# A change to a kernel

A Trainium2 kernel in raw Bass. Each change is traced through the code before it is run; then its result is given, and at the end why.

## The inputs

From the reference program:

~~~python
kernel_name = 'mk_gnn_resnorm_d2_gnn_r16_3ba587'
~~~

The reference program's inputs, by name, type and shape:

~~~text
x: float32 [625, 512]
src: int32 [20625]
dst: int32 [20625]
edge_type_2: int32 [20625]
L0_gnn_W: float32 [512, 512]
L0_gnn_b: float32 [512]
L0_gnn_gamma: float32 [512]
L0_gnn_beta: float32 [512]
L1_gnn_basis1: float32 [30, 512, 512]
L1_gnn_att1: float32 [2, 30]
L1_gnn_gate_w1: float32 [2, 512, 1]
L1_gnn_root1: float32 [512, 512]
L1_gnn_bias1: float32 [512]
L1_gnn_basis2: float32 [30, 512, 512]
L1_gnn_att2: float32 [2, 30]
L1_gnn_gate_w2: float32 [2, 512, 1]
L1_gnn_root2: float32 [512, 512]
L1_gnn_bias2: float32 [512]
~~~

## The kernel

This version passes the check below. Parts that the changes do not touch are left out, as marked.

~~~python
import itertools
from contextlib import ExitStack
import numpy as np
import concourse.bass as bass
from concourse import mybir
F32 = mybir.dt.float32
F32R = mybir.dt.float32r
F16 = mybir.dt.float16
BF16 = mybir.dt.bfloat16
U16 = mybir.dt.uint16
I32 = mybir.dt.int32
ALU = mybir.AluOpType
ACT = mybir.ActivationFunctionType
AX = mybir.AxisListType
P = 128
N = 625
D = 512
E = 20625
NB = 30
R = 2
PC = 125
NC = N // PC
KC = D // P
N2 = N + 1
HALF = ((0, 320), (320, N2 - 320))
T = -(-E // P)
G = 6
NG = T // G
SG = 3
NW = T // SG
W = 16
WIN = R * W
BW = N - 1 + W
ROWS = T // 2
MAXW = -(-N // W)
V_GATE, V_BIAS1, V_B, V_GAMMA, V_BETA, NV = 0, 2 * R, 2 * R + 1, 2 * R + 2, 2 * R + 3, 2 * R + 4
assert T == NG * G and T == 2 * ROWS and G == 2 * SG
KB = 16
MB = D // KB
CH = 8
SUB = 4
# ... lines 42 to 50 stand in the diff
SWAPPED = [i ^ 1 for i in range(32)]
def gnn_block(nc, x, src, dst, etype, W0, b0, gamma, beta,
              basis1, att1, gate1, root1, bias1, basis2, att2, gate2, root2, bias2, out):
    ctx = ExitStack()
    def sem(name):
        return ctx.enter_context(nc.semaphore(name))
    def sb(name, shape, dt, scope=ctx):
        return scope.enter_context(nc.sbuf_tensor(name, shape, dt))
    def share(*phases):
        def length(tensors):
            return sum(int(np.prod(shape[1:])) * (2 if dt in (F16, BF16, U16) else 4) for _, shape, dt in tensors)
        made = {}
        for i, tensors in enumerate(phases):
            scope = ctx if i == len(phases) - 1 else ExitStack()
            for name, shape, dt in tensors:
                made[name] = sb(name, shape, dt, scope)
            if scope is ctx:
                rest = max(map(length, phases)) - length(tensors)
                if rest:
                    sb(f"after_{name}", [P, -(-rest // 4)], F32)
            else:
                scope.close()
        return made
    with ctx:
        reg_r = share([("basis_ring", [P, RING, SUB, D], F32)], [("res", [PC, NC, D], F32)])
# ... lines 76 to 87 stand in the diff
                      [("BB", [PC, NC * R * N + 6], F32R)])
        w0_raw, xw, rows_i, vec_rows, BB = (reg_b[n] for n in ("w0_raw", "xw", "rows_i", "vec_rows", "BB"))
        reg_x = share([("B", [PC, NC, R, BW], U16), ("edgeT", [P, 3, T], F32), ("key", [P, T], F32),
                       ("key2", [P, T], F32), ("base_b", [P, NW], F32), ("beyond", [P, T], F32),
                       ("vec_rows_q", [NV, D], F32)],
                      [("hlT", [P, 2, KC, N2], F32R)])
        B, edgeT, key, key2, base_b, beyond, vec_rows_q, hlT = (
            reg_x[n] for n in ("B", "edgeT", "key", "key2", "base_b", "beyond", "vec_rows_q", "hlT"))
        reg_z = share([("xT_full", [P, KC, N2], F32)],
# ... lines 97 to 105 left out
        reg_q = share([("w0T_full", [P, KC, D], F32)],
                      [("w0T_lo", [P, KC, D], F32R), ("w0T_hi", [P, KC, D], F32R)], [("hf", [P, KC, N], F32)],
                      [("r1T", [P, KC, N], F32)], [("root2_raw", [P, KC, D], F32)],
# ... lines 109 to 112 left out
        reg_e = share([("rows_f", [ROWS, 3, 2, P], F32)], [("tile_f", [1, T], F32), ("tile_i", [1, T], I32)],
# ... lines 114 to 118 left out
        iota_f = sb("iota_f", [P, KEYS], F16)
        ones_r = sb("ones_r", [PC, P], F32R)
        ones_f = sb("ones_f", [P, P], F32)
        mm = sb("mm", [ROWS, 2, 2], F32)
        gmm = sb("gmm", [1, 4, NW], F32)
        base_i = sb("base_i", [1, NW], I32)
# ... lines 125 to 130 left out
        S = sb("S", [P, 2, 2, SUB, KB, R], F32)
# ... lines 132 to 156 left out
        w_half, w_merged, w_both = sem("w_half"), sem("w_merged"), sem("w_both")
        w_hi, w_lo = sem("w_hi"), sem("w_lo")
# ... lines 159 to 164 left out
        free_act, free_dve = sem("free_act"), sem("free_dve")
        vchain = sem("vchain")
        achain = sem("achain")
# ... lines 168 to 175 stand in the diff
        xw_ready = sem("xw_ready")
        at_ready, dinv_ready = sem("at_ready"), sem("dinv_ready")
        z_hi, z_ready = sem("z_hi"), sem("z_ready")
# ... lines 179 to 200 left out
        turned = [("xT", 0), ("xT", 1)] + [("w0T", k) for k in range(KC)] + [("xT", c) for c in range(2, NC)]
        use("att", "dve")
        for name in turned:
            use(name, "dve")
        for c in range(NC):
            use(("xw", c), "act")
# ... lines 207 to 242 left out
        def bank(name):
            return psM[:, uses[name] % 4, :]
        def wait_full(eng, name):
            eng.wait_ge(main_full, uses[name] + 1)
        def release(ins, name, by):
            assert releaser[uses[name]] == by
            ins.then_inc(free_act if by == "act" else free_dve, 1)
# ... lines 250 to 262 left out
        def bases(q):
            first = min(BG * q, NB - BG)
            return slice(first, first + BG)
        def own(q):
            return BG * q - bases(q).start
        def turned_parts(i):
            what, c = turned[i]
            n = slice(c * PC, (c + 1) * PC)
            if what == "xT":
                return xT_hi[:, :, n], xT_lo[:, :, n], bank(turned[i])[:, 0:KC * PC].rearrange("p (k n) -> p k n", k=KC)
            return w0T_hi[:, c, :], w0T_lo[:, c, :], bank(turned[i])
        def w_block(L, kc):
# ... lines 275 to 288 stand in the diff
                .then_inc(edges_in, 16)
            eng.dma_start(rows_i[whole:ROWS, a].rearrange("t h e -> t (h e)")[:, 0:E - whole * 2 * P],
                          v[whole * 2 * P:E].rearrange("(t e) -> t e", t=1)).then_inc(edges_in, 16)
        block = ctx.enter_context(nc.Block())
        @block.sync
        def _(sp):
# ... lines 295 to 299 left out
            def load(n):
                L, c, q = n // (CH * SUB), n // SUB % CH, n % SUB
# ... lines 302 to 306 left out
            for n in range(2 * CH * SUB):
                load(n)
                if n == RING - 1:
                    for row, vec in ((V_GATE, gate1[:, :, 0]), (V_GATE + R, gate2[:, :, 0]), (V_BIAS1, bias1.unsqueeze(0)),
                                     (V_B, b0.unsqueeze(0)), (V_GAMMA, gamma.unsqueeze(0)), (V_BETA, beta.unsqueeze(0))):
                        sp.dma_start(vec_rows[row:row + vec.shape[0], :], vec).then_inc(vec_in, 16)
# ... lines 313 to 318 left out
        def _(pool):
            chained = [0]
            def link(ins):
                chained[0] += 1
                ins.then_inc(pchain, 1)
                pool.wait_ge(pchain, chained[0])
            at = E % P
            for a, value in enumerate((-1, N - 1, 0)):
                nc.gpsimd.memset(rows_i[64:ROWS, a, 1, at:], value).then_inc(rows_set, 1)
# ... lines 328 to 331 left out
            nc.gpsimd.iota(iota_f[:], pattern=[[1, KEYS]], base=0, channel_multiplier=0,
                           allow_small_or_imprecise_dtypes=True).then_inc(consts, 1)
            nc.gpsimd.memset(mhalf[:], -0.5).then_inc(consts, 1)
            nc.gpsimd.memset(ones_f[:], 1.0).then_inc(consts, 1)
            nc.gpsimd.memset(BB[:, NC * R * N:].bitcast(F32), 0.0).then_inc(consts, 1)
# ... lines 337 to 339 left out
            def inverse_root(t, width, by=rstd_ready):
                nc.gpsimd.tensor_tensor(t, t, mhalf[0:t.shape[0], 0:width], ALU.pow).then_inc(by, 1)
# ... lines 342 to 344 left out
            for kc in range(KC):
                for j in range(JB):
                    pool.dma_start(root1_raw[32 * j:32 * j + 32, kc],
# ... lines 348 to 352 left out
            def root1_low(k):
                pool.wait_ge(root_hi, k + 1)
                nc.gpsimd.tensor_tensor(in_q(root1_lo[:, k]), natural(root1_raw[:, k]), in_q(root1_hi[:, k].bitcast(F32)),
# ... lines 356 to 372 left out
            pool.dma_start(bias2_b[:], bias2.unsqueeze(0).broadcast_to([PC, D])).then_inc(bias2_in, 16)
# ... lines 374 to 377 left out
        def _(pe):
# ... lines 379 to 385 left out
            def basis_part(n):
                cc, q = n // SUB, n % SUB
# ... lines 388 to 395 left out
                for j in range(JB):
                    m = nc.tensor.matmul(psW[32 * j:32 * j + 32, cc % 2, :],
                                         S[:, cc % 2, cc // CH, q].rearrange("p k r -> p (k r)"),
                                         ring[:, n % RING, j, :], start=(q == 0), stop=(q == SUB - 1))
                m.then_inc(basis_used, 1)
            parts_done = [0]
            def basis_upto(n):
# ... lines 403 to 409 stand in the diff
                wait_free(pe, ("edge", a))
                for h in range(2):
                    last[0] = nc.tensor.transpose(bank(("edge", a))[:, h * ROWS:(h + 1) * ROWS], rows_f[:, a, h, :],
# ... lines 413 to 415 left out
            for i, h in itertools.product(range(2), range(2)):
                last[0] = nc.tensor.transpose(bank("minmax")[0:1, i * T + h:(i + 1) * T:2], mm[:, i, h:h + 1],
                                              ident[0:ROWS, 0:ROWS])
            done()
            def turn(i):
                what, c = turned[i]
# ... lines 422 to 431 left out
            def xw_part(i):
                c, k = i // KC, i % KC
                n = slice(c * PC, (c + 1) * PC)
                pe.wait_ge(in_lo, 3 + k if c == 0 else 1 + KC + c)
                if k == 0:
                    wait_free(pe, ("xw", c))
                mm3(bank(("xw", c))[0:PC, :], xT_hi[:, k, n], xT_lo[:, k, n], w0T_hi[:, k], w0T_lo[:, k],
                    k == 0, k == KC - 1)
                if k == KC - 1:
                    done()
            pe.wait_ge(base_ready, 1)
            wait_free(pe, "base")
            last[0] = nc.tensor.matmul(bank("base")[:, 0:NW], ones_f[0:1, :], gmm[0:1, 0, :], start=True, stop=True)
            done()
            pe.wait_ge(att_in, 16 * 2)
            pe.wait_ge(spread_ready, SUB)
            wait_free(pe, "att")
            for q in range(SUB):
                last[0] = nc.tensor.matmul(bank("att")[:, 2 * R * q:2 * R * (q + 1)],
                                           spread[:, q * P:(q + 1) * P],
                                           att_t[:].rearrange("p l r -> p (l r)"), start=True, stop=True)
            done()
# ... lines 454 to 475 stand in the diff
                    with pe.Fori(0, T) as t:
                        pe.wait_ge(gen_ready, r * T + t + 1)
                        nc.tensor.matmul(psE[0:PC, 0, 0:KEYS], oh_src[:, 0, 0:PC], oh_key[:, 0, :],
                                         start=True, stop=True).then_inc(gen_used, 1)
            pe.wait_ge(vec_permuted, 1)
            wait_free(pe, "vec")
            for i, rows in enumerate((vec_rows_q, vec_rows)):
                for k in range(KC):
# ... lines 484 to 490 stand in the diff
                for c in range(NC):
                    last[0] = nc.tensor.matmul(bank("deg")[0:PC, 2 * c:2 * c + 2], AT[:, s, c * PC:(c + 1) * PC],
# ... lines 493 to 499 stand in the diff
                for c in range(c0, c1):
# ... lines 501 to 507 stand in the diff
                    for s in range(NC):
                        pe.wait_ge(z_ready, s + 1)
                        for i in range(2):
# ... lines 511 to 514 left out
                    for b in BB_STEPS[2 * f + h]:
                        wait_free(pe, ("bb", b))
                        o = bank(("bb", b)).bitcast(BF16)
                        for i, q in enumerate(range(4 * b, min(4 * b + 4, NC * R * NC))):
                            d, t, s = q // (R * NC), q // NC % R, q % NC
                            last[0] = nc.tensor.transpose(o[0:PC, i * P:i * P + PC],
# ... lines 521 to 528 stand in the diff
                for f in range(KC):
# ... lines 530 to 535 stand in the diff
                for k in range(KC):
                    last[0] = nc.tensor.transpose(bank(("x1T", c))[:, k * PC:(k + 1) * PC],
                                                  xs[:, c, k * P:(k + 1) * P], ident[0:PC, 0:PC])
# ... lines 539 to 545 stand in the diff
                for f in range(KC):
                    wait_free(pe, ("root1", f, h))
                    for k in range(KC):
                        mm3(bank(("root1", f, h))[:, 0:n], root1_hi[:, k, f * P:(f + 1) * P], root1_lo[:, k, f * P:(f + 1) * P],
                            hlT[:, 0, k, a:a + n], hlT[:, 1, k, a:a + n], k == 0, k == KC - 1)
# ... lines 551 to 557 stand in the diff
                for h, (a, n) in enumerate(HALF):
                    if L == 1:
                        pe.wait_ge(t_ready, NC + (h + 1) * KC)
# ... lines 561 to 568 left out
                pe.wait_ge(w_lo, R * KC * (L + 1))
                for c in range(NC):
                    n = slice(c * PC, (c + 1) * PC)
                    for r in range(R):
# ... lines 573 to 578 left out
                        if (c, r) == (0, 0):
                            pe.wait_ge(gate_rows_ready, 2 * (L + 1))
                            wait_free(pe, ("gate", L))
                            for d in range(NC):
                                last[0] = nc.tensor.matmul(bank(("gate", L))[0:PC, R * d:R * d + R],
                                                           gate_rows[:, d * PC:(d + 1) * PC], pair_sum[:],
# ... lines 585 to 591 stand in the diff
                    wait_free(pe, ("h", f, h))
                    for d in range(NC):
                        if f == 0 and h == 0:
                            pe.wait_ge(zg_ready, R * (d + 1))
                        for r in range(R):
                            at = (d * R + r) * N + a
                            for i in range(2):
                                last[0] = nc.tensor.matmul(bank(("h", f, h))[:, 0:n], zg[:, i, d, r, f * P:(f + 1) * P],
# ... lines 600 to 606 stand in the diff
                if c == 0:
                    pe.wait_ge(root_ready, KC + 1)
                n = slice(c * PC, (c + 1) * PC)
# ... lines 610 to 612 left out
                for d in range(NC):
                    if c == 0:
                        pe.wait_ge(zg_ready, R * NC + R * (d + 1))
                    for r in range(R):
                        at = (d * R + r) * N + c * PC
                        for i in range(2):
                            last[0] = nc.tensor.matmul(bank(("out", c))[0:PC, :], BB[:, at:at + PC], zg[:, i, d, r, :],
# ... lines 620 to 622 left out
        def _(act):
            act.wait_ge(rows_set, 3)
            edge_rows(act, 0, src)
            edge_rows(act, 2, etype)
            for L, a in enumerate((att1, att2)):
                act.dma_start(att_t[:, L, :], a.rearrange("r b -> b r"), allow_slow_non_contiguous=True) \
                    .then_inc(att_in, 16)
            chained = [0]
            def link(ins):
                chained[0] += 1
                ins.then_inc(achain, 1)
                act.wait_ge(achain, chained[0])
            def w_first(pp):
                act.wait_ge(basis_used, SUB * (2 * pp + 1))
                if pp:
                    act.wait_ge(w_merged, pp)
                for r in range(R):
                    nc.scalar.activation(half[:, r, :], psW[:, 0, :], ACT.Copy, scale=mask_h[:, r:r + 1]) \
                        .then_inc(w_half, 1)
            def w_high(pp):
                if pp == WBLK - 2:
                    act.wait_ge(adj_used, T)
                elif pp == WBLK - 1:
                    act.wait_ge(root_ready, KC)
                elif pp >= WBLK:
                    act.wait_ge(main_full, uses[("Z", 0, NC - 1, R - 1)] + 1)
                for r in range(R):
                    act.wait_ge(w_both, R * pp + r + 1)
                    hi, full = w_block(pp // KC, pp % KC)[:, r, 0, :], both[:, r, :]
# ... lines 652 to 667 stand in the diff
                .then_inc(b_zero, 1)
            def turned_high(i):
# ... lines 670 to 689 stand in the diff
            act.sem_inc(vec_ready, 1)
            act.wait_ge(free_act, releaser[:uses[("xw", NC - 1)] + 1].count("act"))
            act.wait_ge(dinv_ready, 1)
# ... lines 693 to 698 stand in the diff
                    wait_full(act, ("bb", b))
                    release(nc.scalar.activation(BB[:, 4 * b * PC:(4 * b + n) * PC].rearrange("p (b n) -> p b n", b=n),
# ... lines 701 to 707 stand in the diff
                    act.wait_ge(bn_ready, f)
                    nc.scalar.activation(hf[:, f - 1, :], hf[:, f - 1, :], ACT.Gelu, bias=bn[:, 1, f - 1:f],
                                         scale=bn[:, 0, f - 1:f]).then_inc(gelu_done, 1)
            act.wait_ge(root1_in, 16 * KC * JB)
            act.wait_ge(main_full, uses[("agg0", KC - 1, 1)] + 1)
            for k in range(KC):
                nc.scalar.activation(in_q(root1_hi[:, k]), natural(root1_raw[:, k]), ACT.Copy).then_inc(root_hi, 1)
            def x1_hi(c):
                wait_full(act, ("x1T", c))
                nc.scalar.activation(hlT[:, 0, :, c * PC:(c + 1) * PC],
                                     bank(("x1T", c))[:, 0:KC * PC].rearrange("p (k n) -> p k n", k=KC),
                                     ACT.Copy).then_inc(t_hi, 1)
            act.wait_ge(free_act, releaser[:uses[("bb", NBB - 1)] + 1].count("act"))
            for c in range(NC):
                act.wait_ge(rstd_ready, KC + 1 + c)
                nc.scalar.activation(xs[:, c, :], x_sum[:, c, :], ACT.Identity, bias=lnm[:, 1, c:c + 1],
                                     scale=lrs[:, c:c + 1]).then_inc(x1_ready, 1)
                if 0 < c <= EARLY:
                    x1_hi(c - 1)
            w_high(3)
            w_first(4)
            for h, (a, n) in enumerate(HALF):
                for f in range(KC):
                    wait_full(act, ("root1", f, h))
                    n = min(n, N - a)
                    release(nc.scalar.activation(r1T[:, f, a:a + n], bank(("root1", f, h))[:, 0:n], ACT.Identity,
                                                 bias=vecT[:, 0, f, V_BIAS1:V_BIAS1 + 1]), ("root1", f, h), "act")
                    if h == 0 and EARLY + f < NC:
                        x1_hi(EARLY + f)
                    if (h, f) == (1, 1):
                        w_high(4)
                        w_first(5)
            def gates_and_z(L):
                for h, (a, n) in enumerate(HALF):
                    wait_full(act, ("gate_rows", L, h))
                    ins = nc.scalar.activation(gate_rows[:, a:a + n], bank(("gate_rows", L, h))[0:2 * R, 0:n], ACT.Copy)
                    link(ins)
                    act.sem_inc(free_act, 1)
                    act.sem_inc(gate_rows_ready, 1)
# ... lines 747 to 750 left out
                act.sem_inc(free_act, 1)
                act.sem_inc(gate_ready, 1)
                for c in range(NC):
                    for r in range(R):
                        wait_full(act, ("Z", L, c, r))
                        nc.scalar.activation(zg[:, 0, c, r, :], bank(("Z", L, c, r))[0:PC, :], ACT.Copy,
                                             scale=gate[:, L, c, r:r + 1]).then_inc(zg_hi, 1)
                    if L == 0 and c == 2:
                        w_high(5)
                        w_first(6)
                    if L == 1 and c == 1:
                        act.wait_ge(root2_in, 16 * KC * JB)
                        nc.scalar.activation(root2_hi[:], root2_raw[:], ACT.Copy).then_inc(root_hi, 1)
            gates_and_z(0)
            for h, (a, n) in enumerate(HALF):
                n = min(n, N - a)
                for f in range(KC):
                    i = KC * h + f
                    act.wait_ge(h_sum, i + 1)
                    nc.scalar.activation(hlT[:, 0, f, a:a + n], r1T[:, f, a:a + n], ACT.Relu).then_inc(t_hi, 1)
                    if i == 2:
                        w_high(6)
                        w_first(7)
            w_high(7)
            gates_and_z(1)
        @block.vector
        def _(dve):
            chained = [0]
            def link(ins):
                chained[0] += 1
                ins.then_inc(vchain, 1)
                dve.wait_ge(vchain, chained[0])
# ... lines 783 to 785 left out
            v.tensor_copy(ones_r[:], ones_f[0:PC, :])
# ... lines 787 to 789 left out
            for q in range(SUB):
                v.tensor_copy(spread[:, q * P:(q + 1) * P].rearrange("p (b k) -> p b k", k=KB),
                              ident[0:NB, bases(q)].unsqueeze(2).broadcast_to([NB, BG, KB])).then_inc(spread_ready, 1)
            dve.wait_ge(edges_in, 16 * 6)
            link(v.tensor_copy(rows_f[:], rows_i[:]))
            dve.sem_inc(rows_ready, 1)
            for i, op in enumerate((ALU.min, ALU.max)):
                last = v.tensor_reduce(mm[:, i, :], rows_f[:, 1], AX.X, op)
            last.then_inc(minmax_ready, 1)
            for a in range(3):
                wait_full(dve, ("edge", a))
                to, ps = (ap.rearrange(how, h=2) for ap, how in ((edgeT[:, a, :], "p (t h) -> p h t"),
                                                                 (bank(("edge", a))[:, 0:T], "p (h t) -> p h t")))
                link(v.tensor_copy(to, ps) if a < 2 else
                     v.tensor_scalar(to, ps, 0.0, float(W), ALU.not_equal, ALU.mult))
                dve.sem_inc(free_dve, 1)
            wait_full(dve, "minmax")
            for i, op in enumerate((ALU.min, ALU.max)):
                last = v.tensor_reduce(gmm[0:1, i, :], bank("minmax")[0:1, i * T:(i + 1) * T]
                                       .rearrange("p (g t) -> p g t", t=SG), AX.X, op)
            link(last)
            dve.sem_inc(free_dve, 1)
            dve.sem_inc(base_ready, 1)
            chunk = beyond
            link(v.tensor_scalar(chunk[:], edgeT[:, 0, :], float(PC), None, ALU.is_ge))
            for c in range(2, NC):
                link(v.scalar_tensor_tensor(out=chunk[:], in0=edgeT[:, 0, :], scalar=float(c * PC), in1=chunk[:],
# ... lines 817 to 823 stand in the diff
            link(v.tensor_copy(base_b[:], bank("base")[:, 0:NW]))
            dve.sem_inc(free_dve, 1)
            link(v.tensor_tensor(key2[:].rearrange("p (g t) -> p g t", t=SG),
                                 edgeT[:, 1, :].rearrange("p (g t) -> p g t", t=SG),
                                 base_b[:].unsqueeze(2).broadcast_to([P, NW, SG]), ALU.subtract))
# ... lines 829 to 834 stand in the diff
                for i, r in itertools.product(range(2), range(R)):
                    for l in range(2):
                        last = v.tensor_tensor(S[:, i, l, :, :, r], mask_k[:].unsqueeze(1).broadcast_to([P, SUB, KB]),
                                               att[:, l, :, (i + r) % R].unsqueeze(2).broadcast_to([P, SUB, KB]), ALU.mult)
                link(last)
                dve.sem_inc(free_dve, 1)
                link(v.memset(S[0:own(SUB - 1) * KB, :, :, SUB - 1], 0.0))
                dve.sem_inc(ident_in, 1)
            def rounds():
                link(v.tensor_tensor(gmm[0:1, 2, :], gmm[0:1, 1, :], gmm[0:1, 0, :], ALU.subtract))
                link(v.tensor_reduce(gmm[0:1, 3, 0:1], gmm[0:1, 2, :], AX.X, ALU.max))
                link(v.tensor_scalar(spans[:], iota_f[0:1, 1:MAXW + 1], float(W), gmm[0:1, 3, 0:1], ALU.mult, ALU.is_le))
                link(v.tensor_reduce(more_f[:], spans[:], AX.X, ALU.add))
                link(v.tensor_copy(more_i[:], more_f[:]))
            def turned_low(i):
                dve.wait_ge(in_hi, i + 1)
                hi, lo, ps = turned_parts(i)
                link(v.tensor_tensor(lo, ps, hi.bitcast(F32), ALU.subtract))
                dve.sem_inc(free_dve, 1)
                dve.sem_inc(in_lo, 1)
            def w_merge(pp):
# ... lines 856 to 861 stand in the diff
                                            in1=half[:, 1, :], op0=ALU.mult, op1=ALU.add))
                link(v.stream_shuffle(both[:, 1, :], half[:, 1, :], SWAPPED))
                dve.sem_inc(w_both, 1)
                dve.sem_inc(w_merged, 1)
            def w_low(pp):
                for r in range(R):
                    dve.wait_ge(w_hi, R * pp + r + 1)
                    block_w = w_block(pp // KC, pp % KC)
                    lo, full, hi = block_w[:, r, 1, :], both[:, r, :], block_w[:, r, 0, :].bitcast(F32)
# ... lines 871 to 879 stand in the diff
                    dve.wait_ge(win_added, w)
# ... lines 881 to 911 stand in the diff
                ROUND = 8
                v.tensor_copy(tile_f[:].rearrange("p (g t) -> p g t", t=SG),
                              gmm[0:1, 0, :].unsqueeze(2).broadcast_to([1, NW, SG])).then_inc(round_step, 1)
                dve.wait_ge(round_step, 1)
                with dve.Fori(0, more) as r:
                    steps = (
                        lambda: v.tensor_scalar(key2[:], key2[:], float(W), None, ALU.subtract),
                        lambda: v.tensor_scalar(key[:], key2[:], float(W), 1000.0, ALU.is_ge, ALU.mult),
                        lambda: v.tensor_scalar(beyond[:], key2[:], 0.0, 1000.0, ALU.is_lt, ALU.mult),
                        lambda: v.tensor_tensor(key[:], key[:], beyond[:], ALU.add),
                        lambda: v.tensor_tensor(key[:], key[:], key2[:], ALU.add),
                        lambda: v.tensor_tensor(key[:], key[:], edgeT[:, 2, :], ALU.add),
                        lambda: v.tensor_scalar(tile_f[:], tile_f[:], float(W), float(N - 1), ALU.add, ALU.min),
                        lambda: v.tensor_copy(tile_i[:], tile_f[:]))
                    for i, step in enumerate(steps):
# ... lines 927 to 929 left out
                    with dve.Fori(0, T) as t:
                        dve.wait_ge(round_step, (r + 1) * ROUND + 1)
                        v.tensor_scalar(oh_src[:, 0, 0:P], iota_f[:, 0:P], edgeT[:, 0, bass.ds(t, 1)], None, ALU.is_equal)
                        v.tensor_scalar(oh_key[:, 0, :], iota_f[:, 0:KEYS], key[:, bass.ds(t, 1)], None,
                                        ALU.is_equal).then_inc(gen_ready, 1)
                        at = nc.values_load(tile_i[0:1, bass.ds(t, 1)], engines=[mybir.EngineType.DVE], min_val=0,
                                            max_val=N - 1)
                        to = B[:, :, :, bass.ds(at, W)]
                        dve.wait_ge(gen_used, r * T + t + 1)
                        v.tensor_tensor(to, to, psE[0:PC, 0, 0:NC * WIN]
                                        .rearrange("p (c t w) -> p c t w", c=NC, t=R), ALU.add).then_inc(gen_added, 1)
                        dve.wait_ge(gen_added, r * T + t + 1)
            for c in range(NC):
# ... lines 943 to 949 stand in the diff
            dve.sem_inc(deg_ready, 1)
            dve.wait_ge(dinv_ready, 1)
            for c in range(NC):
                last = v.tensor_scalar(diag[:, c, :], ident[0:PC, 0:PC], dinv_p[:, c:c + 1], None, ALU.mult)
            last.then_inc(diag_ready, 1)
            for c in range(NC):
                dve.wait_ge(z_hi, c + 1)
# ... lines 957 to 962 stand in the diff
                dve.sem_inc(free_dve, 1)
            def bn_finish(f):
                e = slice(f, f + 1)
# ... lines 966 to 969 left out
            for f in range(KC):
                e = slice(f, f + 1)
                for h, (a, n) in enumerate(HALF):
                    n = min(n, N - a)
                    wait_full(dve, ("agg0", f, h))
                    link(v.tensor_tensor(hf[:, f, a:a + n], bank(("agg0", f, h))[:, 0:n], dinv_b[:, a:a + n], ALU.mult))
                    dve.sem_inc(free_dve, 1)
# ... lines 977 to 984 stand in the diff
                if f == 0:
# ... lines 986 to 991 stand in the diff
                link(v.bn_aggr(lag[:, c, :], lst[:, c, :]))
            def variance(c):
# ... lines 994 to 998 left out
            def residual_sum(c):
# ... lines 1000 to 1002 left out
                dve.sem_inc(free_dve, 1)
            residual_sum(0)
            for c in range(NC):
                v.bn_stats(lst[:, c, :], x_sum[:, c, :]).then_inc(vchain, 1)
                chained[0] += 1
                if c + 1 < NC:
                    residual_sum(c + 1)
                else:
                    dve.wait_ge(vchain, chained[0])
# ... lines 1012 to 1019 stand in the diff
                dve.wait_ge(t_hi, c + 1)
                n = slice(c * PC, (c + 1) * PC)
                ins = v.tensor_tensor(hlT[:, 1, :, n], bank(("x1T", c))[:, 0:KC * PC].rearrange("p (k n) -> p k n", k=KC),
                                      hlT[:, 0, :, n].bitcast(F32), ALU.subtract)
                link(ins)
                dve.sem_inc(free_dve, 1)
# ... lines 1026 to 1037 stand in the diff
                dve.wait_ge(gate_ready, L + 1)
                for c in range(NC):
                    for r in range(R):
# ... lines 1041 to 1045 left out
                        dve.sem_inc(free_dve, 1)
                        dve.sem_inc(zg_ready, 1)
                    if L == 0 and c == 1:
                        w_merge(5)
                    if L == 0 and c == 3:
                        w_low(5)
# ... lines 1052 to 1056 left out
            w_merge(6)
            for h, (a, n) in enumerate(HALF):
                n = min(n, N - a)
                for f in range(KC):
# ... lines 1061 to 1064 left out
                    dve.sem_inc(free_dve, 1)
                    dve.sem_inc(h_sum, 1)
# ... lines 1067 to 1070 left out
                    if i == 3:
                        w_low(6)
                    if i == 6:
                        w_merge(7)
            w_low(7)
            z_parts(1)
            dve.wait_ge(bias2_in, 16)
            dve.wait_ge(basis_used, 2 * CH * SUB)
            for c in range(NC):
# ... lines 1080 to 1084 left out
                dve.sem_inc(free_dve, 1)
# ... lines 1086 to 1090 left out
_INS = ["x", "src", "dst", "edge_type_2", "L0_gnn_W", "L0_gnn_b", "L0_gnn_gamma", "L0_gnn_beta",
        "L1_gnn_basis1", "L1_gnn_att1", "L1_gnn_gate_w1", "L1_gnn_root1", "L1_gnn_bias1",
        "L1_gnn_basis2", "L1_gnn_att2", "L1_gnn_gate_w2", "L1_gnn_root2", "L1_gnn_bias2"]
def kernel(**inputs):
# ... lines 1095 to 1098 left out
    for name in _INS:
        a = np.ascontiguousarray(inputs[name])
        arrays[f"in_{name}_dram"] = a
        args.append(nc.dram_tensor(f"in_{name}_dram", a.shape, mybir.dt.from_np(a.dtype), kind="ExternalInput").ap())
    out = nc.dram_tensor("out_0_dram", (N, D), F32, kind="ExternalOutput").ap()
# ... lines 1104 to 1106 left out
~~~

## The check

Each version is built for the chip and then run in the instruction-level simulator with its race detector on. The run must end, and the outputs must be finite and agree with the reference within bounds. A version can fail by a data race, a semaphore race, a deadlock, NaN or inf, wrong values, a read of memory that it has not written, or a refusal by the build. The simulator fills memory that was never written with NaN and refuses most reads of bytes that still belong to an earlier tile.

## Change 1, to the kernel above

~~~diff
--- before.py
+++ after.py
@@ -42,9 +42,9 @@
 JB = MB // CH
 BG = P // KB
 RING = 4
-OH = 12
-GA = 4
+OH = 3 * G
 KEYS = NC * WIN
+PLACES = PC + PC % 2
 WBLK = 6
 EPS = 1e-5
 WIDE = PC // 16 * 16
@@ -76,12 +76,12 @@
         ring, res = reg_r["basis_ring"], reg_r["res"]
         half = sb("w_half", [P, 2, D], F32)
         both = sb("w_both", [P, 2, D], F32)
-        w_old = share([("oh_key", [P, OH, KEYS], F16), ("oh_diff", [P, 3, GA * P], F16),
-                       ("oh_src", [P, 3, G * P], F16)],
+        w_old = share([("oh_key", [P, OH, KEYS], F16), ("oh_src", [P, 3, G * P], F16),
+                       ("key_pairs", [P, T, 2], F16), ("place_pairs", [P, T, 2], F16)],
                       [("before_root1_raw", [P, KC, D], F32), ("root1_raw", [P, KC, D], F32)],
                       [("w45", [P, 2, R, 2, D], F32R)])
-        oh_key, oh_diff, oh_src, root1_raw, w45 = (
-            w_old[n] for n in ("oh_key", "oh_diff", "oh_src", "root1_raw", "w45"))
+        oh_key, oh_src, key_pairs, place_pairs, root1_raw, w45 = (
+            w_old[n] for n in ("oh_key", "oh_src", "key_pairs", "place_pairs", "root1_raw", "w45"))
         w03 = sb("w03", [P, 4, R, 2, D], F32R)
         reg_b = share([("w0_raw", [P, KC, D], F32), ("xw", [PC, NC, D], F32), ("rows_i", [ROWS, 3, 2, P], I32),
                        ("vec_rows", [NV, D], F32)],
@@ -168,8 +168,6 @@
         rows_ready = sem("rows_ready")
         minmax_ready = sem("minmax_ready")
         base_ready = sem("base_ready")
-        place_ready = sem("place_ready")
-        src_ready = sem("src_ready")
         key_ready, adj_used = sem("key_ready"), sem("adj_used")
         win_added = sem("win_added")
         in_lo, in_hi = sem("in_lo"), sem("in_hi")
@@ -275,14 +273,13 @@
             b = L * KC + kc
             return w03[:, b % WBLK] if b % WBLK < 4 else w45[:, b % WBLK - 4]
         FIRST_XW = 4
+        PARTS_IN = 15
         FIRST_TURNS = 3
         TURN_AT = {0: (3,), 1: (4, 5), 2: (6, 7), 3: (8,)}
         TURNED_LOW_AT = {1: (0, 1), 2: (2, 3), 3: (4, 5), 4: (6, 7), 5: (8,)}
         ROUNDS_AT = 12
-        FIRST_AT = {8: 0, 17: 1}
-        HIGH_AT = {13: 0, 22: 1}
-        MERGE_AT = {11: 0, 20: 1}
-        LOW_AT = {14: 0, 23: 1}
+        MERGE_AT = {16: 0}
+        LOW_AT = {19: 0}
         def edge_rows(eng, a, v):
             whole = E // (2 * P)
             eng.dma_start(rows_i[0:whole, a], v[0:whole * 2 * P].rearrange("(t h e) -> t h e", h=2, e=P)) \
@@ -403,7 +400,7 @@
                 n = (n + 1) // 2 * 2 - 1
                 for i in range(parts_done[0], n + 1):
                     basis_part(i)
-                parts_done[0] = n + 1
+                parts_done[0] = max(parts_done[0], n + 1)
             pe.wait_ge(consts, 4)
             pe.wait_ge(rows_ready, 1)
             for a in range(3):
@@ -454,22 +451,20 @@
             for i in range(FIRST_TURNS):
                 turn(i)
             for g in range(NG):
-                pe.wait_ge(src_ready, g + 1)
+                pe.wait_ge(key_ready, g + 1)
                 if g >= 2:
                     pe.wait_ge(win_added, 2 * (g - 1))
                 for j in range(G):
                     t = g * G + j
-                    pe.wait_ge(key_ready, t + 1)
                     at = j // SG * KEYS
                     nc.tensor.matmul(psE[0:PC, g % 2, at:at + KEYS], oh_src[:, g % 3, j * P:j * P + PC],
                                      oh_key[:, t % OH, :], start=(j % SG == 0), stop=(j % SG == SG - 1)) \
                         .then_inc(adj_used, 1)
                 for i in TURN_AT.get(g, ()):
                     turn(i)
-                if FIRST_XW <= g < FIRST_XW + NC * KC // 2:
-                    xw_part(2 * (g - FIRST_XW))
-                    xw_part(2 * (g - FIRST_XW) + 1)
-                basis_upto(9 * g // 10)
+                if FIRST_XW <= g < FIRST_XW + NC * KC:
+                    xw_part(g - FIRST_XW)
+                basis_upto(min(2 * g // 3 - 2, PARTS_IN))
             more = nc.values_load(more_i[0:1, 0:1], engines=[mybir.EngineType.PE], min_val=0, max_val=N // W)
             with pe.If(more > 0):
                 with pe.Fori(0, more) as r:
@@ -484,7 +479,6 @@
                     at = (i * KC + k) * NV
                     last[0] = nc.tensor.transpose(bank("vec")[:, at:at + NV], rows[:, k * P:(k + 1) * P], ident[0:NV, 0:NV])
             done()
-            basis_upto(24)
             wait_free(pe, "deg")
             for s in range(NC):
                 pe.wait_ge(at_ready, s + 1)
@@ -493,7 +487,7 @@
                                                ones_r[:, 0:2], start=(s == 0 and c == 0),
                                                stop=(s == NC - 1 and c == NC - 1), skip_group_check=True)
             done()
-            basis_upto(25)
+            basis_upto(17)
             pe.wait_ge(diag_ready, 1)
             for h, (c0, c1) in enumerate(((0, 4), (4, NC))):
                 wait_free(pe, ("dinv", h))
@@ -501,7 +495,7 @@
                     last[0] = nc.tensor.matmul(bank(("dinv", h))[:, (c - c0) * PC:(c - c0 + 1) * PC], ones_f[0:PC, :],
                                                diag[:, c, :], start=True, stop=True)
                 done()
-            basis_upto(26)
+            basis_upto(19)
             for f in range(KC):
                 for h, (a, n) in enumerate(HALF):
                     wait_free(pe, ("agg0", f, h))
@@ -521,8 +515,7 @@
                                                           B[:, s, t, d * PC:(d + 1) * PC].bitcast(BF16),
                                                           ident16[0:PC, 0:PC])
                         done()
-                basis_upto((28, 30, 31, 32)[f])
-            basis_upto(33)
+                basis_upto((21, 23, 25, 27)[f])
             for c in range(NC):
                 pe.wait_ge(gelu_done, KC)
                 wait_free(pe, ("g", c))
@@ -530,6 +523,7 @@
                     last[0] = nc.tensor.transpose(bank(("g", c))[0:PC, f * P:(f + 1) * P],
                                                   hf[:, f, c * PC:(c + 1) * PC], ident[:])
                 done()
+            basis_upto(29)
             def x1_turned(c):
                 pe.wait_ge(x1_ready, c + 1)
                 wait_free(pe, ("x1T", c))
@@ -539,7 +533,7 @@
                 done()
             for c in range(EARLY):
                 x1_turned(c)
-                basis_upto((35, 36, 37)[c])
+                basis_upto((31, 33, 35)[c])
             pe.wait_ge(root_ready, KC)
             for h, (a, n) in enumerate(HALF):
                 pe.wait_ge(t_ready, (EARLY, NC)[h])
@@ -551,7 +545,7 @@
                     done()
                     if h == 0 and EARLY + f < NC:
                         x1_turned(EARLY + f)
-                    basis_upto(39 + KC * h + f)
+                    basis_upto((37, 37, 39, 39, 41, 41, 43, 43)[KC * h + f])
             def gates_and_z(L):
                 if L == 0:
                     pe.wait_ge(gw_ready, 1)
@@ -585,7 +579,7 @@
                                                            start=True, stop=True)
                             done()
                         if L == 0:
-                            basis_upto(47 + 7 * (R * c + r) // 5)
+                            basis_upto((45, 47, 47, 49, 51, 51, 53, 55, 55, 57)[R * c + r])
             gates_and_z(0)
             for h, (a, n) in enumerate(HALF):
                 for f in range(KC):
@@ -600,7 +594,7 @@
                                                            BB[:, at:at + n], start=(d + r + i == 0),
                                                            stop=(d == NC - 1 and r + i == 2))
                     done()
-                    basis_upto(min(60 + KC * h + f, 2 * CH * SUB - 1))
+                    basis_upto((57, 59, 59, 61, 61, 63, 63, 63)[KC * h + f])
             gates_and_z(1)
             for c in range(NC):
                 wait_free(pe, ("out", c))
@@ -652,16 +646,6 @@
                     if pp < KC:
                         hi, full = in_q(hi), natural(full)
                     nc.scalar.activation(hi, full, ACT.Copy).then_inc(w_hi, 1)
-            def places(g):
-                for j in range(GA):
-                    nc.scalar.activation(oh_diff[:, g % 3, j * P:(j + 1) * P], iota_f[:, 0:P], ACT.Abs,
-                                         bias=edgeT[:, 0, g * G + j:g * G + j + 1], scale=-1.0).then_inc(achain, 1)
-                chained[0] += GA
-                act.wait_ge(achain, chained[0])
-                if g >= 3:
-                    act.wait_ge(adj_used, G * (g - 2))
-                nc.scalar.activation(oh_src[:, g % 3, 0:GA * P], oh_diff[:, g % 3, :], ACT.Relu,
-                                     bias=ones_f[:, 0:1], scale=-1.0).then_inc(src_ready, 1)
             act.wait_ge(consts, 4)
             counts = B[:].rearrange("p s t n -> p (s t n)").bitcast(F32)
             nc.scalar.activation(counts, ones_f[0:PC, 0:1].broadcast_to(list(counts.shape)), ACT.Copy, scale=0.0) \
@@ -670,20 +654,19 @@
                 wait_full(act, turned[i])
                 hi, _, ps = turned_parts(i)
                 nc.scalar.activation(hi, ps, ACT.Copy).then_inc(in_hi, 1)
-            act.wait_ge(place_ready, 1)
-            for g in range(NG):
-                places(g)
-                if g in FIRST_AT:
-                    w_first(FIRST_AT[g])
-                if g in HIGH_AT:
-                    w_high(HIGH_AT[g])
-                if g in range(FIRST_XW + 4, FIRST_XW + 4 + 2 * NC, 2):
-                    c = (g - FIRST_XW - 4) // 2
-                    wait_full(act, ("xw", c))
-                    release(nc.scalar.activation(xw[:, c, :], bank(("xw", c))[0:PC, :], ACT.Copy), ("xw", c), "act")
-                for i in TURNED_LOW_AT.get(g, ()):
-                    turned_high(i)
-            w_first(2)
+            def xw_out(c):
+                wait_full(act, ("xw", c))
+                release(nc.scalar.activation(xw[:, c, :], bank(("xw", c))[0:PC, :], ACT.Copy), ("xw", c), "act")
+            for i in range(len(turned)):
+                turned_high(i)
+            xw_out(0)
+            w_first(0)
+            xw_out(1)
+            xw_out(2)
+            w_high(0)
+            xw_out(3)
+            w_first(1)
+            xw_out(4)
             wait_full(act, "vec")
             link(nc.scalar.activation(vecT[:].rearrange("p i k v -> p (i k v)"), bank("vec")[:, 0:2 * KC * NV], ACT.Copy))
             act.sem_inc(free_act, 1)
@@ -693,6 +676,7 @@
             for c in range(NC):
                 nc.scalar.activation(z[:, 0, c, :], xw[:, c, :], ACT.Copy, scale=dinv_p[:, c:c + 1]).then_inc(z_hi, 1)
             act.wait_ge(z_ready, NC)
+            w_first(2)
             for f in range(KC + 1):
                 for b in [b for step in BB_STEPS[2 * f:2 * f + 2] for b in step]:
                     n = min(4, NC * R * NC - 4 * b)
@@ -701,7 +685,9 @@
                                                  bank(("bb", b)).bitcast(U16)[0:PC, 0:n * P]
                                                  .rearrange("p (b n) -> p b n", b=n)[:, :, 0:PC], ACT.Copy),
                             ("bb", b), "act")
-                if f == 2:
+                if f == 1:
+                    w_high(1)
+                if f == KC:
                     w_high(2)
                     w_first(3)
                 if f:
@@ -817,7 +803,7 @@
                                             op0=ALU.is_ge, op1=ALU.add))
             link(v.scalar_tensor_tensor(out=edgeT[:, 0, :], in0=chunk[:], scalar=-float(PC), in1=edgeT[:, 0, :],
                                         op0=ALU.mult, op1=ALU.add))
-            dve.sem_inc(place_ready, 1)
+            v.tensor_copy(place_pairs[:], edgeT[:, 0, :].unsqueeze(2).broadcast_to([P, T, 2]))
             link(v.scalar_tensor_tensor(out=edgeT[:, 2, :], in0=chunk[:], scalar=float(WIN), in1=edgeT[:, 2, :],
                                         op0=ALU.mult, op1=ALU.add))
             wait_full(dve, "base")
@@ -829,6 +815,7 @@
             link(v.tensor_scalar(key[:], key2[:], float(W), 1000.0, ALU.is_ge, ALU.mult))
             link(v.tensor_tensor(key[:], key[:], key2[:], ALU.add))
             link(v.tensor_tensor(key[:], key[:], edgeT[:, 2, :], ALU.add))
+            link(v.tensor_copy(key_pairs[:], key[:].unsqueeze(2).broadcast_to([P, T, 2])))
             def build_S():
                 wait_full(dve, "att")
                 att = bank("att")[:, 0:2 * R * SUB].rearrange("p (q l r) -> p l q r", q=SUB, l=2)
@@ -856,6 +843,7 @@
                 dve.wait_ge(w_half, R * (pp + 1))
                 dve.wait_ge(basis_used, SUB * (2 * pp + 2))
                 dve.wait_ge(w_hi, R * pp)
+                dve.wait_ge(w_lo, R * pp)
                 v.scalar_tensor_tensor(out=both[:, 0, :], in0=psW[:, 1, :], scalar=mask_h[:, 1:2], in1=half[:, 0, :],
                                        op0=ALU.mult, op1=ALU.add).then_inc(w_both, 1)
                 link(v.scalar_tensor_tensor(out=half[:, 1, :], in0=psW[:, 1, :], scalar=mask_h[:, 0:1],
@@ -871,9 +859,10 @@
                     if pp < KC:
                         lo, full, hi = in_q(lo), natural(full), in_q(hi)
                     v.tensor_tensor(lo, full, hi, ALU.subtract).then_inc(w_lo, 1)
-            def add_window(w):
+            def window_at(w):
+                return nc.values_load(base_i[0:1, w:w + 1], engines=[mybir.EngineType.DVE], min_val=0, max_val=N - 1)
+            def add_window(w, at):
                 g, h = w // 2, w % 2
-                at = nc.values_load(base_i[0:1, w:w + 1], engines=[mybir.EngineType.DVE], min_val=0, max_val=N - 1)
                 if h == 0:
                     dve.wait_ge(adj_used, G * (g + 1))
                 if w:
@@ -881,31 +870,35 @@
                 to = B[:, :, :, bass.ds(at, W)]
                 v.tensor_tensor(to, to, psE[0:PC, g % 2, h * KEYS:(h + 1) * KEYS]
                                 .rearrange("p (c t w) -> p c t w", c=NC, t=R), ALU.add).then_inc(win_added, 1)
-            for t in range(T):
-                if t >= OH:
-                    dve.wait_ge(adj_used, t - OH + 1)
-                if t % G >= GA:
-                    v.tensor_scalar(oh_src[:, t // G % 3, t % G * P:(t % G + 1) * P], iota_f[:, 0:P],
-                                    edgeT[:, 0, t:t + 1], None, ALU.is_equal)
-                v.tensor_scalar(oh_key[:, t % OH, :], iota_f[:, 0:KEYS], key[:, t:t + 1], None, ALU.is_equal) \
+            def one_hots(out, pairs, first, n, width):
+                pair = iota_f[:, 0:width].rearrange("p (k i) -> p k i", i=2)
+                shape = [P, n, width // 2, 2]
+                return v.tensor_tensor(out, pair.unsqueeze(1).broadcast_to(shape),
+                                       pairs[:, first:first + n].unsqueeze(2).broadcast_to(shape), ALU.is_equal)
+            for g in range(NG):
+                if g >= 3:
+                    dve.wait_ge(adj_used, G * (g - 2))
+                at = [window_at(w) for w in range(2 * (g - 2), 2 * (g - 1))] if g >= 2 else []
+                src = oh_src[:, g % 3].rearrange("p (t e) -> p t e", t=G)[:, :, 0:PLACES]
+                one_hots(src.rearrange("p t (k i) -> p t k i", i=2), place_pairs, g * G, G, PLACES)
+                one_hots(oh_key[:, g * G % OH:g * G % OH + G].rearrange("p t (k i) -> p t k i", i=2), key_pairs, g * G, G, KEYS) \
                     .then_inc(key_ready, 1)
-                if t == G - 1:
+                if g == 0:
                     v.tensor_copy(base_i[:], gmm[0:1, 0, :])
                     build_S()
                     dve.wait_ge(b_zero, 1)
-                if t % G == G - 1:
-                    for i in TURNED_LOW_AT.get(t // G, ()):
-                        turned_low(i)
-                if t == ROUNDS_AT * G:
+                for i in TURNED_LOW_AT.get(g, ()):
+                    turned_low(i)
+                for i, w in enumerate(range(2 * (g - 2), 2 * (g - 1)) if g >= 2 else ()):
+                    add_window(w, at[i])
+                if g == ROUNDS_AT:
                     rounds()
-                if t % G in (1, 3) and t > 2 * G:
-                    add_window(t // SG - 4)
-                if t % G == 3 and t // G in MERGE_AT:
-                    w_merge(MERGE_AT[t // G])
-                if t % G == 3 and t // G in LOW_AT:
-                    w_low(LOW_AT[t // G])
+                if g in MERGE_AT:
+                    w_merge(MERGE_AT[g])
+                if g in LOW_AT:
+                    w_low(LOW_AT[g])
             for w in range(NW - 4, NW):
-                add_window(w)
+                add_window(w, window_at(w))
             dve.wait_ge(win_added, NW)
             more = nc.values_load(more_i[0:1, 0:1], engines=[mybir.EngineType.DVE], min_val=0, max_val=N // W)
             with dve.If(more > 0):
@@ -943,7 +936,6 @@
                 link(v.tensor_tensor(AT[:, c], B[:, c, 0, 0:N2], B[:, c, 1, 0:N2], ALU.add))
                 d = AT[:, c, c * PC:(c + 1) * PC]
                 v.tensor_tensor(d, d.bitcast(F32), ident[0:PC, 0:PC], ALU.add).then_inc(at_ready, 1)
-            w_merge(2)
             wait_full(dve, "deg")
             link(v.tensor_copy(deg[:], bank("deg")[0:PC, 0:2 * NC:2]))
             dve.sem_inc(free_dve, 1)
@@ -957,6 +949,7 @@
                 v.scalar_tensor_tensor(out=z[:, 1, c, :], in0=xw[:, c, :], scalar=dinv_p[:, c:c + 1],
                                        in1=z[:, 0, c, :].bitcast(F32), op0=ALU.mult, op1=ALU.subtract) \
                     .then_inc(z_ready, 1)
+            w_merge(1)
             for h, (c0, c1) in enumerate(((0, 4), (4, NC))):
                 wait_full(dve, ("dinv", h))
                 link(v.tensor_copy(dinv_b[:, c0 * PC:c1 * PC], bank(("dinv", h))[:, 0:(c1 - c0) * PC]))
@@ -977,8 +970,6 @@
                     last = v.bn_stats(bst[:, f, h, :], hf[:, f, a:a + n])
                     if h == 0 and f:
                         bn_finish(f - 1)
-                if f == 2:
-                    w_low(2)
                 link(last)
                 link(v.bn_aggr(bag[:, f, :], bst[:, f].rearrange("p h s -> p (h s)")))
                 v.tensor_scalar(bn[:, 2, e], bag[:, f, 1:2], EPS, None, ALU.add).then_inc(var_ready, 1)
@@ -986,6 +977,10 @@
                     dve.wait_ge(vec_ready, 1)
                 link(v.tensor_tensor(bn[:, 3, e], bag[:, f, 0:1], vecT[:, 1, f, V_B:V_B + 1], ALU.add))
                 link(v.tensor_tensor(bn[:, 3, e], vecT[:, 1, f, V_B:V_B + 1], bn[:, 3, e], ALU.subtract))
+                if f == 1:
+                    w_low(1)
+                if f == 2:
+                    w_merge(2)
             bn_finish(KC - 1)
             def statistics(c, full):
                 link(v.bn_stats(lst[:, c, :], full))
@@ -1012,8 +1007,6 @@
                 link(v.bn_aggr(lag[:, c, :], lst[:, c, :]))
                 v.tensor_scalar(lnm[:, 0, c:c + 1], lag[:, c, 0:1], -1.0, None, ALU.mult)
                 variance(c)
-                if c == 1:
-                    w_merge(3)
             dve.wait_ge(free_act, releaser[:uses[("bb", NBB - 1)] + 1].count("act"))
             v.memset(hlT[:, :, :, N:N2].bitcast(F32), 0.0)
             def x1_lo(c):
@@ -1026,12 +1019,14 @@
                 dve.sem_inc(t_ready, 1)
             for c in range(EARLY):
                 x1_lo(c)
-            w_low(3)
+            w_low(2)
+            w_merge(3)
             for c in range(EARLY, NC):
                 x1_lo(c)
             gw = vecT[:, 0, :, V_GATE:V_GATE + 2 * R].rearrange("p k (l r) -> p l k r", l=2)
             link(v.tensor_copy(gw_hl[:, :, :, 0], gw))
             v.tensor_tensor(gw_hl[:, :, :, 1], gw, gw_hl[:, :, :, 0].bitcast(F32), ALU.subtract).then_inc(gw_ready, 1)
+            w_low(3)
             w_merge(4)
             w_low(4)
             def z_parts(L):
~~~

### Trace

1. Hunks in order.
   - Constants: `OH` 12→18, `GA` removed, `PLACES` = 126.
   - `w_old`: `oh_diff` removed, `key_pairs` and `place_pairs` added, offsets move.
   - Semaphores `place_ready` and `src_ready` removed.
   - Tables: `PARTS_IN`, `MERGE_AT` {16:0}, `LOW_AT` {19:0}.
   - `basis_upto` takes a max.
   - PE group loop: `key_ready` per group, one `xw_part` per group, new basis limits. Later PE limits change too.
   - ACT: `places` removed; the order of `turned_high`, `xw_out`, `w_first` and `w_high` is new.
   - DVE: place pairs and key pairs, a `w_lo` wait in `w_merge`, split `add_window`, batched `one_hots`, moved merges and lows.

2. Sizes. T = 162, NG = 27, NW = 54, KEYS = 160. `oh_key` takes 18·160·2 = 5760 B, `oh_src` 4608, pairs 648 each: 11664 B. The other phases are 16384 B, so the region does not grow.

3. Does the `root1_raw` DMA (bytes 8192–16384) hit live data? It overlaps `oh_src` from 8192 and the pairs at 10368–11664. Its wait is among the lines left out. In the passing code `oh_src` slot 2 lay at 9984–11520 and group 26 uses slot 26%3 = 2, so that load was already ordered after the last matmul. The last matmul follows `pe.wait_ge(key_ready, g + 1)` with 27, incremented by the last `one_hots`, which is the last reader of `key_pairs`; the place read precedes it on the strict-FIFO DVE queue. The overlap closes. `w_high(4)` writes bytes 0–8192 after `adj_used` T. The fallback uses slot 0 at 5760–6016 and key slot 0, both below 8192.

4. Are the `one_hots` operands legal? Output is [128, 6, 63, 2] or [128, 6, 80, 2]; iota is [1→6, 63, 2]; pairs are [6, 1→63, 2]. Each has three free dimensions, and the Trainium skill's scalar-operand page gives the tensor-tensor layout three 3-D patterns. All are SBUF and start at partition 0, so the quadrant hazard does not apply. PE reads `j * P:j * P + PC`, 125 columns; 126 are written.

5. Does fp16 lose keys? Places are -1 to 124. A key is at most 624 + 1000 + 144 = 1768, below 2048, hence an exact integer.

6. Who writes the pairs before they are read? `v.tensor_copy(place_pairs...)` has no link, which raises a stale-read question, as the Vector page warns that DRAIN is no fence. Later DVE instructions are linked, the last being `link(v.tensor_copy(key_pairs...))`; waiting for a later completion in the FIFO covers the earlier copy. `edgeT[:, 0]` was linked before it. Likewise `base_i` is copied at g=0, `build_S` links afterwards, and its first load is at g=2.

7. Slot reuse. At g=3, slots 0–5 and `oh_src` slot 0 are rewritten after `adj_used` ≥ 6. At g=14 the wait is 72, groups 0–11, and group 11 shares slot 2. At g=26 it is 144, groups 0–23. All fit.

8. Window and PE cycle. DVE g=2 waits `adj_used` 6 and adds windows 0, 1; PE group 2 waits `win_added` 2. Middle: DVE 14 adds windows 24, 25 after 78; PE 14 waits 26. Last: DVE 26 adds 48, 49; PE 26 waits 50; the tail adds 50–53. DVE g increments `key_ready` before waiting for group g-2, so no cycle forms.

9. Turns. `turn(3)` reuses att's bank, freed in `build_S` at DVE 0. `turn(4)`, `(5)` after group 1 need lows 0, 1 from DVE 1. DVE 2 needs turns 2, 3, issued by the end of PE group 0. `turn(6)`, `(7)` need lows 2, 3; `turn(8)` needs low 4 from DVE 3, which needs turn 4 after group 1. ACT runs all `turned_high` in order, each behind `wait_full`. No cycle.

10. xw. Parts 0–19 run at g=4–23, ending xw 0..4 at 7, 11, 15, 19, 23. xw 0–3 reuse turned banks 5–8. xw 4 at g=20 reuses xw 0, freed by `xw_out(0)`. Vec reuses xw 1, freed before `w_high(0)`.

11. Basis in the loop. g=0 gives -2, rounded to -3; the max keeps 0 where the old assignment would leave -2. Limits reach 1 at g=5, 3 at 8, 7 at 14, 9 at 17, 11 at 20, 13 at 23, 15 at 26. `w_first(0)` needs 4 uses (g=8). `w_merge(0)` at DVE 16 needs 8 uses (g=14) and `w_half` 2. `w_low(0)` at DVE 19 needs `w_high(0)`, which follows xw 2 at PE 15 and the merge. `w_first(1)` needs 12 uses (g=20). Part 8 can use psW bank 0 after `w_first(0)`, part 12 bank 1 after the merge. Exact waits in `basis_part` are left out; the freeing events precede in any case.

12. Does the new `dve.wait_ge(w_lo, R * pp)` block its own engine? DVE order is merge 0, low 0, merge 1, low 1, merge 2, low 2, merge 3, low 3, merge 4, low 4, merge 5, low 5, merge 6, low 6, merge 7, low 7. Each wait is already served, and `both` is not overwritten before its low is read.

13. Middle stage. Merge 1 needs 16 uses (part 15) and `w_half` 4: met. `w_first(2)` needs 20: limits 17 then 19 come before agg0. PE then waits on `z_ready`, already met by DVE before merge 1. Agg limits 21, 23, 25, 27: parts 24+ need `w_first(2)`. `w_high(1)` at ACT f=1 needs the bb blocks after agg0(1,1); DVE frees both f=1 banks before `w_low(1)`. Merge 2 at DVE f=2 needs 24 uses (PE f=1). At ACT f=4, `w_first(3)` needs 28 uses: limit 27 precedes the PE wait on `gelu_done`, so the last Gelu is not stuck.

14. Later stage. Parts 28–31 need merge 2; merge 3 needs 32 uses, met after `x1_turned(0)`, and sits after `x1_lo(2)`, whose `t_hi` 3 ACT gives before `w_high(3)`. `w_first(4)` needs 36 uses: limit 35 after `x1_turned(2)`. Merge 4 needs 40: limit 39 at root1 step 2. ACT step 5 waits in `w_first(5)` for 44, given at PE step 6; that step's bank comes from step 2, already released. No cycle there.

15. L=0 gates. Limit 47 at i=1 feeds merge 5 (48). Parts 52, 53 at i=6 need merge 5, which DVE does after Z i=3. `w_first(6)` after Z i=5 needs 52: limit 51 at i=4. Limit 55 at i=7 feeds merge 6 (56). In h, 59 at step 1 feeds `w_first(7)` (60) at ACT step 2; parts 60, 61 need merge 6, done before the sums; 63 at step 5 feeds merge 7 (64) at step 6.

16. Removed names. The printed waits on `place_ready` and `src_ready` go with `places` and the PE loop; `GA`, `FIRST_AT` and `HIGH_AT` lose their printed users. The ordering they gave, edgeT to ACT and `oh_src` to PE, is now carried inside DVE and by `key_ready`. BB still follows `act.wait_ge(z_ready, NC)`, so xw is not overwritten early.

17. Weighing. No printed line yields a fault. The riskiest access is the pair tables under `root1_raw`, closed by the key_ready→adj_used chain of step 3; the next is ACT step 5 waiting for part 43, closed by the bank already free. The forecast is a pass, with the residue in left-out lines.

Verdict before the run: it passes the check (chance of passing: 86 in 100).

### Result

The version passed the check. It also gave the right result on a Trainium2 chip.

## Why change 1 passed

A near version failed with a data race:

~~~text
RaceCondition: Single-core race (core 0)
READ(w_half) without proper synchronization with prior op WRITE(w_half) which is DVE instruction #223, but this READ is only synchronized with DVE instructions through #221.
Prior Instruction I-3747 : DVE TensorScalarPtr out=[dt.float32@w_half_set+512:[[1024, 128], [1, 512]]] in=[dt.float32@psW_set+512:[[1024, 128], [1, 512]], dt.float32@mask_h_set:[[2, 128], [1, 1]], dt.float32@w_half_set+512:[[1024, 128], [1, 512]]] op0=AluOpType.mult reverse0=False op1=AluOpType.add reverse1=False apply_transpose=False is_tensor_scalar_addr=False is_scalar_tensor_tensor=True is_tensor_tensor_scan=False negate_second_output=False  update:S[vchain]++1
[cut]
~~~

From that version to this one:

~~~diff
--- before.py
+++ after.py
@@ -971,8 +971,4 @@
                     if h == 0 and f:
                         bn_finish(f - 1)
-                if f == 1:
-                    w_low(1)
-                if f == 2:
-                    w_merge(2)
                 link(last)
                 link(v.bn_aggr(bag[:, f, :], bst[:, f].rearrange("p h s -> p (h s)")))
@@ -982,4 +978,8 @@
                 link(v.tensor_tensor(bn[:, 3, e], bag[:, f, 0:1], vecT[:, 1, f, V_B:V_B + 1], ALU.add))
                 link(v.tensor_tensor(bn[:, 3, e], vecT[:, 1, f, V_B:V_B + 1], bn[:, 3, e], ALU.subtract))
+                if f == 1:
+                    w_low(1)
+                if f == 2:
+                    w_merge(2)
             bn_finish(KC - 1)
             def statistics(c, full):
~~~

The easiest break is the DVE helper `link`. It raises `chained[0]` and waits on `vchain` when called, but puts the increment on an instruction that may have been issued earlier.

In the BatchNorm loop, `last = v.bn_stats(...)` stays unlinked until `link(last)`. The near version called `w_merge(2)` in that gap. The `bn_stats` increment then fires before those of the merge but is counted after them, so each `vchain` wait in the merge can be met one instruction early. The message shows this: the write of `half[:, 1, :]` (`w_half_set+512`, `S[vchain]++1`) is DVE #223, while the read is ordered only through #221. The reader, not named, is likely `v.stream_shuffle(both[:, 1, :], half[:, 1, :], SWAPPED)`.

This version closes `link(last)`, `bn_aggr` and both `bn[:, 3, e]` links before `w_merge(2)`, so increments and counts agree. Moving `w_low(1)` is not what matters: `w_low` calls no `link`, and the kernel before the change had `w_low(2)` in that same gap harmlessly.

The rule comes from the code and the message. The Vector page adds that DRAIN does not make a same-engine read after write safe. The near version on a chip: not run.

The trace in hindsight. The forecast was right. Steps 8 and 11 to 15 decided it: their window, bank and basis counts recount correctly and exclude a cycle on the printed lines. The trace missed the closest risk: steps 12 and 13 place merge 2 by `basis_used` and `w_lo` only and never ask whether an increment on `vchain` is still pending when `w_merge` links. Step 17 ranks the pair tables as riskiest instead. Step 3 rests on the left-out wait before the `root1_raw` load, step 10 on the left-out order of `use` for vec, step 11 on the left-out waits in `basis_part`. The clean run settles these doubts for the simulator, and the chip's right result agrees.

To carry over. When a helper that counts on a shared chain semaphore is moved, check that no earlier instruction is still waiting to be given its increment by a later `link`; otherwise the helper's waits can be met one instruction early.
